# A change to a kernel

A Trainium2 kernel in raw Bass. Each change is traced through the code before it is run; then its result is given, and at the end why.

## The inputs

The reference program's inputs, by name, type and shape:

~~~text
x: float32 [2048, 64]
adj: int32 [2048, 2048]
L0_gnn_W: float32 [64, 64]
L0_gnn_a: float32 [128, 1]
L1_gnn_W: float32 [64, 64]
L1_gnn_a: float32 [128, 1]
L2_gnn_W: float32 [2, 64, 64]
L2_gnn_lin_w: float32 [2, 128, 32]
L2_gnn_lin_b: float32 [2, 32]
L2_gnn_attn: float32 [2, 32, 1]
L2_gnn_mlp_w: float32 [192, 64]
L2_gnn_mlp_b: float32 [64]
L3_gnn_w_k: float32 [64, 8]
L3_gnn_w_q: float32 [64, 8]
~~~

## The kernel

This version passes the check below. Parts that the changes do not touch are left out, as marked.

~~~python
import math
from contextlib import ExitStack
import concourse.bass as bass
from concourse import mybir
P = 128
N = 2048
F = 64
NB = N // P
CH = 1024
NCH = N // CH
CB = CH // P
HB = CB // 2
BANK = 512
U = 4
GAT = 4
EMB = 8
# ... lines 17 to 21 left out
SPAN = WIN * EXPS * 128 * (1 - 2.0 ** -12)
SLOPE = 0.2
PARTS = 3
KR = PARTS * PARTS * EMB
# ... lines 26 to 32 stand in the diff
    _at += _width
WIDTH = _at
def program(nc, xT_d, cst_d, adjT_d, out_d):
    f32, bf16, f8 = mybir.dt.float32, mybir.dt.bfloat16, mybir.dt.float8e4
# ... lines 37 to 39 left out
    with ctx:
        def sb(name, shape, dt=f32):
            return ctx.enter_context(nc.sbuf_tensor(name, shape, dt))
        def ps(name, shape):
            return ctx.enter_context(nc.psum_tensor(name, shape, f32))
        def sem(name):
            return ctx.enter_context(nc.semaphore(name))
# ... lines 47 to 53 left out
        wB = sb("wB", [P, N])
        aB = sb("aB", [P, N])
        KQ = wB[:].bitcast(bf16).rearrange("p (c t n) -> p c t n", c=NCH, t=2)
        accf = aB
        rowsum = aB[:].rearrange("p (c n) -> p c n", c=NCH)
        row3 = sb("row3", [PARTS, CH], bf16)
# ... lines 60 to 63 left out
        ident, center, pick = const("ident"), const("center"), const("pick")
        wt = const("wt").rearrange("p (l f) -> p l f", l=GAT)
        mw = const("mw").rearrange("p (t f) -> p t f", t=3)
        wkq, mb, win = const("wkq"), const("mb"), const("win")
        wTt = const("wTt")[0:F].rearrange("p (l k) -> p l k", l=GAT)
        av = const("av")[0:F].rearrange("p (l t) -> p l t", l=GAT)
# ... lines 70 to 73 left out
        ones3 = sb("ones3", [PARTS, P], bf16)
        onesf = sb("onesf", [P, F])
        onef2 = sb("onef2", [2, P])
        c16 = sb("c16", [P, P])
        mhalf = sb("mhalf", [P, CB])
        lnS = sb("lnS", [P, 1])
        cb = sb("cb", [P, 2])
        x = sb("x", [P, NCH, BANK])
        xq = sb("xq", [P, NCH, BANK])
        hq = sb("hq", [P, NCH, BANK])
        g = sb("g", [P, NCH, BANK])
        h0 = sb("h0", [P, NCH, BANK])
# ... lines 86 to 92 stand in the diff
        sq = sb("sq", [P, NCH, BANK])
        Wh = [sb(f"Wh{k}", [P, NB, F]) for k in range(2)]
        level = sb("level", [P, NB, WIN], bf16)
# ... lines 96 to 110 left out
        wS = sb("wS", [P, CB])
        r1 = sb("r1", [P, CB])
        r2 = sb("r2", [P, CB])
        w3 = sb("w3", [P, NB, PARTS], bf16)
        kq = sb("kq", [P, CB, 2, EMB])
        kqr = sb("kqr", [P, CB, 2, EMB])
        parts = sb("parts", [P, CB, 2, PARTS, EMB], bf16)
        Kst = sb("Kst", [P, CB, KPAD], bf16)
        Qst = sb("Qst", [P, CB, KPAD], bf16)
        vm = sb("vm", [P, CB])
        m3 = sb("m3", [P, CB, PARTS], bf16)
        seed = sb("seed", [P, 2])
        cg = h0
# ... lines 124 to 126 left out
        X = [ps(f"X{k}", [P, CH]) for k in range(2)]
        PROD = [ps(f"PROD{k}", [P, BANK]) for k in range(2)]
        S = ps("S", [P, BANK])
        M = ps("M", [P, BANK])
        EA = [M, S]
        EB = PROD
# ... lines 133 to 148 left out
        h_ready = sem("h_ready")
        var_psum = sem("var_psum")
        var_ready = sem("var_ready")
        r_ready = sem("r_ready")
# ... lines 153 to 157 left out
        wB_psum = sem("wB_psum")
        wB_ready = sem("wB_ready")
# ... lines 160 to 162 left out
        vext_ready = sem("vext_ready")
        vrow_psum = sem("vrow_psum")
# ... lines 165 to 171 left out
        nv_ready = sem("nv_ready")
        x_written = sem("x_written")
        x_masked = sem("x_masked")
# ... lines 175 to 181 stand in the diff
        c2_psum = sem("c2_psum")
        cg_ready = sem("cg_ready")
        sq2_ready = sem("sq2_ready")
# ... lines 185 to 205 left out
        block = ctx.enter_context(nc.Block())
        N_C = 7
        def blocks(c, hh):
# ... lines 209 to 214 stand in the diff
            return slice(c * CH, (c + 1) * CH)
        def half_cols(c, hh):
            return slice(c * CH + hh * BANK, c * CH + (hh + 1) * BANK)
# ... lines 218 to 230 left out
        def _(pool):
            pool.memset(onesf[:], 1.0).then_inc(consts, 1)
            pool.memset(mhalf[:], -0.5).then_inc(consts, 1)
            pool.memset(ones3[:], 1.0).then_inc(consts, 1)
# ... lines 235 to 240 left out
            def inverse_root(dst, src):
                n_root[0] += 1
                pool.wait_ge(var_ready, n_root[0])
                pool.tensor_tensor(dst, src, mhalf[:], ALU.pow).then_inc(r_ready, 1)
            def below_one(c):
                pool.tensor_scalar(xq[:, c, :], x[:, c, :], -1.0, None, ALU.add).then_inc(xq_ready, 1)
            def mix_terms(c):
                pool.wait_ge(h0_ready, c + 1)
                pool.tensor_scalar(hq[:, c, :], h0[:, c, :], SLOPE, None, ALU.mult).then_inc(hq_ready, 1)
                pool.tensor_scalar(xq[:, c, :], h0[:, c, :], SLOPE, -(1 - SLOPE), ALU.mult, ALU.add).then_inc(xq_ready, 1)
            def part_of(t, c):
                return t[:, CB * c:CB * (c + 1)]
# ... lines 253 to 260 left out
                        pool.wait_ge(x_new, c + 1)
                        below_one(c)
            for c in range(NCH):
# ... lines 264 to 270 stand in the diff
            act.dma_start(cst[:], cst_d).then_inc(ld_c, 16)
            act.wait_ge(consts, N_C)
            def square(n):
                act.wait_ge(d_psum, n + 1)
                act.activation(sq[:, n % 2, :], EA[n % 2][:], ACT.Square).then_inc(sq_ready, 1)
            def w_row(n):
                act.wait_ge(wrow_psum, n + 1)
                act.activation(row3[:], EB[n % 2][:].bitcast(bf16)[0:PARTS, :], ACT.Copy).then_inc(wrow_ready, 1)
            def w_broadcast(n):
# ... lines 280 to 286 stand in the diff
                for c in range(NCH):
                    act.activation(aB[:, cols(c)], X[c][:], ACT.Identity, bias=nv[:, 1:2],
                                   scale=nv[:, 0:1]).then_inc(nv_ready, 1)
# ... lines 290 to 292 left out
                if t >= U:
                    act.wait_ge(p_free, (t - U) // 2 + 1)
                act.activation(prob[:, t % U, :], X[t % 2][:], ACT.Exp, bias=v2[l % 2][:, k:k + 1]).then_inc(p_ready, 1)
# ... lines 296 to 301 stand in the diff
                    ins = act.activation(eo[:], o[:], ACT.Exp)
                else:
                    ins = act.activation(eo[:], o[:], ACT.Exp, bias=lnS[:, 0:1])
                ins.then_inc(e_ready, 1)
            def centred_copy(c):
                act.wait_ge(c2_psum, c + 1)
                act.activation(cg[:, c, :], EB[c][:], ACT.Copy).then_inc(cg_ready, 1)
                act.activation(sq[:, c, :], EB[c][:], ACT.Square).then_inc(sq2_ready, 1)
            def kq_rows(c):
                act.wait_ge(kT_psum, c + 1)
                for t in range(2):
                    act.activation(KQ[0:KPAD, c, t, :], bank(c, t)[:].bitcast(bf16)[0:KPAD, :],
                                   ACT.Copy).then_inc(kT_ready, 1)
            for n in range(NCH):
                square(n)
            for n in range(NCH):
                w_row(n)
                w_broadcast(n)
            for b in range(NB):
                act.wait_ge(adj_ready, b + 1)
                act.activation(adj[:, b, :], nadj[:, b, :], ACT.Identity, bias=1.0,
# ... lines 323 to 354 stand in the diff
            kq_rows(1)
            def max_row(c):
                act.wait_ge(mrow_psum, c + 1)
                act.activation(KQ[KPAD:KPAD + PARTS, c, 0, :], (M, S)[c][:].bitcast(bf16)[0:PARTS, :],
                               ACT.Copy).then_inc(mrow_ready, 1)
# ... lines 360 to 363 left out
            def turned(n):
                act.wait_ge(zT_psum, n + 1)
                q, c = n // NCH, n % NCH
                new = Y[q % 2][:, CB * c:CB * (c + 1), :].rearrange("p (h b) f -> p b h f", h=2)
                act.activation(new, (S, M)[n % 2][:].rearrange("p (b h f) -> p b h f", b=HB, h=2),
                               ACT.Copy).then_inc(y_ready, 1)
# ... lines 370 to 380 left out
        def _(pe):
            pe.wait_ge(consts, N_C)
            pe.wait_ge(ld_c, 16)
            for l in range(2):
                for t in range(2):
                    pe.matmul(M[0:F, 2 * l + t:2 * l + t + 1], lwT[:, l, t * F:(t + 1) * F],
                              atv[:, l:l + 1], start=True, stop=True)
                last = pe.matmul(M[:, 8 + l:9 + l], lbv[:, l:l + 1].broadcast_to([32, P]), atv[:, l:l + 1],
# ... lines 389 to 391 left out
            for l in range(GAT):
                last = pe.matmul(M[:, 16 + 2 * l:18 + 2 * l], wTt[:, l, :], av[:, l, :], start=True, stop=True)
# ... lines 394 to 396 left out
            def centre(n):
                if n >= 2:
                    pe.wait_ge(x_new, n - 1)
                pe.matmul(EA[n % 2][:], center, x[:, n % 2, :], start=True, stop=True).then_inc(d_psum, 1)
            def column_sums(c, at):
                for b in range(CB):
                    hh, bb = b // HB, b % HB
                    last = pe.matmul(bank(c, hh)[:, at + bb:at + bb + 1], sq[feat(hh), c, bb * P:(bb + 1) * P],
                                     onesf[feat(hh), 0:1], start=True, stop=True)
# ... lines 406 to 410 left out
            def features(n):
                lf, c = n // 2, n % 2
                src = g if lf < 3 else h1
                if lf < 3:
                    pe.wait_ge(g_ready, n + 1)
                    pe.wait_ge(var_ready, n + 1)
                else:
                    pe.wait_ge(h_ready, c + 1)
                for b in range(CB):
                    hh, bb = b // HB, b % HB
                    last = pe.matmul(bank(c, hh)[:, bb * (F + 2):(bb + 1) * (F + 2)], src[feat(hh), c, bb * P:(bb + 1) * P],
                                     wt[feat(hh), lf, :], start=True, stop=True)
                last.then_inc(wh_psum, 1)
            def w_rows(n):
                c = n % 2
                pe.wait_ge(w3_ready, n + 1)
                for b in range(CB):
                    last = pe.transpose(EB[c][:].bitcast(bf16)[0:PARTS, b * P:(b + 1) * P], w3[:, CB * c + b, :], identb[:])
                last.then_inc(wrow_psum, 1)
            def w_broadcast(n):
# ... lines 431 to 437 stand in the diff
                for b in range(CB):
                    hh, bb = b // HB, b % HB
                    col = rr[:, CB * c + b:CB * c + b + 1].broadcast_to([P, F])
                    last = pe.matmul(EB[c][feat(hh), bb * P:(bb + 1) * P], col, ident, start=True, stop=True)
                last.then_inc(rb_psum, 1)
            def value_range(l):
                pe.wait_ge(vext_ready, l + 1)
                pe.transpose(M[0:2, 0:P], vext[:], ident).then_inc(vrow_psum, 1)
                pe.wait_ge(diag_ready, l + 1)
                pe.matmul(M[:, 0:2], onef2[:], diag2[:], start=True, stop=True).then_inc(range_psum, 1)
            def top_levels(l):
                pe.wait_ge(level_ready, l + 1)
                for jb in range(NB):
                    if l == 0:
                        pe.wait_ge(adj8_ready, jb + 1)
                    for q in range(4):
                        last = pe.matmul(M[WIN * q:WIN * (q + 1), :], level[:, jb, :],
                                         adj[:, jb, q * BANK:(q + 1) * BANK], start=jb == 0, stop=jb == NB - 1)
                last.then_inc(top_psum, 1)
                pe.wait_ge(code_ready, l + 1)
                for q in range(4):
                    rows = slice(WIN * q, WIN * (q + 1))
                    last = pe.matmul(X[q // 2][:, (q % 2) * BANK:(q % 2 + 1) * BANK], c16[rows, :], code[rows, :],
                                     start=True, stop=True)
                last.then_inc(nv_psum, 1)
            def mask(l, c, k):
                t = NB * (NCH * l + c) + k
                pe.wait_ge(x_written, t + 1)
                for hh in range(2):
                    last = pe.matmul(X[t % 2][:, hh * BANK:(hh + 1) * BANK], bigI[:], nadj[:, k, half_cols(c, hh)],
                                     start=False, stop=True, skip_group_check=True)
                last.then_inc(x_masked, 1)
            def products(l, c, k):
                t = NB * (NCH * l + c) + k
                pe.wait_ge(p_ready, t + 1)
                for hh in range(2):
                    pe.matmul(PROD[c][feat(hh), :], Wh[l % 2][:, k, :], prob[:, t % U, hh * BANK:(hh + 1) * BANK],
                              start=k == 0, stop=k == NB - 1)
            def sums(l, c, k):
                t = NB * (NCH * l + c) + k
                if k == 1 and t > 1:
                    pe.wait_ge(s_copied, NCH * l + c)
                for strip in range(4):
                    tile, hh = t - 1 + strip // 2, strip % 2
                    last = pe.matmul(S[32 * strip:32 * strip + 32, :], onesf[:, 0:32],
                                     prob[:, tile % U, hh * BANK:(hh + 1) * BANK], start=k == 1, stop=k == NB - 1)
# ... lines 484 to 496 stand in the diff
            def centre_mlp(c):
                pe.wait_ge(x_new, 2 * 2 + c + 1)
# ... lines 499 to 505 stand in the diff
                pe.wait_ge(sq2_ready, c + 1)
                column_sums(c, 0)
                for b in range(CB):
                    hh, bb = b // HB, b % HB
                    last = pe.matmul(bank(c, hh)[:, 16 + bb * 2 * EMB:16 + (bb + 1) * 2 * EMB],
                                     cg[feat(hh), c, bb * P:(bb + 1) * P], wkq[feat(hh), :], start=True, stop=True)
                last.then_inc(kq_psum, 1)
            def first_turn(c):
                for bb in range(HB):
                    last = pe.transpose(X[c][:, bb * P:(bb + 1) * P], cg[:, c, bb * P:(bb + 1) * P], ident)
                last.then_inc(y0_psum, 1)
            def key_rows(c):
                pe.wait_ge(kst_ready, c + 1)
                for t, st in enumerate((Kst, Qst)):
                    for b in range(CB):
                        last = pe.transpose(bank(c, t)[:].bitcast(bf16)[0:KPAD, b * P:(b + 1) * P], st[:, b, :], identb[:])
# ... lines 522 to 528 left out
            for n in range(NCH):
                features(n)
            for n in range(NCH):
# ... lines 532 to 595 stand in the diff
            pe.wait_ge(sq_ready, 8)
            pe.wait_ge(g_ready, 8)
            column_sums(1, 300).then_inc(var_psum, 1)
            centre_again(1)
            keys(1)
# ... lines 601 to 603 left out
            def score(s, c, jb, depth):
                for hh in range(2):
                    pe.matmul(X[s % 2][:, hh * BANK:(hh + 1) * BANK], bigI[:], nadj[:, jb, half_cols(c, hh)],
                              start=True, stop=False)
                for hh in range(2):
                    last = pe.matmul(X[s % 2][:, hh * BANK:(hh + 1) * BANK],
                                     KQ[0:depth, jb // CB, 1, (jb % CB) * P:(jb % CB + 1) * P],
                                     KQ[0:depth, c, 0, hh * BANK:(hh + 1) * BANK], start=False, stop=True)
                last.then_inc(s_ready, 1)
            def max_columns(c):
                pe.wait_ge(max_done, NB * (c + 1))
                for b in range(CB):
                    last = pe.transpose(PROD[b // HB][:, (b % HB) * P:(b % HB + 1) * P],
                                        accf[:, c * CH + b * P:c * CH + (b + 1) * P], ident)
                last.then_inc(maxT_psum, 1)
            def max_rows(c):
                pe.wait_ge(m3_ready, c + 1)
                for b in range(CB):
                    last = pe.transpose((M, S)[c][:].bitcast(bf16)[0:PARTS, b * P:(b + 1) * P], m3[:, b, :], identb[:])
# ... lines 623 to 636 left out
            def propagate(out, c, src, jb):
                for hh in range(2):
                    last = pe.matmul(out[feat(hh), :], src[:, jb, :], att[c][:, jb, hh * BANK:(hh + 1) * BANK],
# ... lines 640 to 689 left out
        def _(dve):
            steps = [0]
            def link(ins):
                steps[0] += 1
                ins.then_inc(dve_step, 1)
                dve.wait_ge(dve_step, steps[0])
            def signal(ins, s, value):
                ins.then_inc(s, 1)
                dve.wait_ge(s, value)
# ... lines 699 to 709 left out
            def variance(c, count):
# ... lines 711 to 716 left out
                ins.then_inc(var_ready, 1)
            def features(n):
                lf, c = n // 2, n % 2
                dst = uv[lf % 2]
                dve.wait_ge(wh_psum, n + 1)
                if lf < 3:
                    dve.wait_ge(r_ready, n + 1)
                for hh in range(2):
                    raw = bank(c, hh)[:, 0:HB * (F + 2)].rearrange("p (b f) -> p b f", f=F + 2)
                    b = blocks(c, hh)
                    if lf < 3:
                        ins = dve.tensor_tensor(dst[:, b, :], raw[:, :, F:F + 2], bcast(rr[:, b], 2), ALU.mult)
                    else:
                        ins = dve.tensor_copy(dst[:, b, :], raw[:, :, F:F + 2])
                    link(ins)
            def feature_rows(n):
                lf, c = n // 2, n % 2
                for hh in range(2):
                    raw = bank(c, hh)[:, 0:HB * (F + 2)].rearrange("p (b f) -> p b f", f=F + 2)
                    b = blocks(c, hh)
                    if lf < 3:
                        ins = dve.tensor_tensor(Wh[lf % 2][:, b, :], raw[:, :, 0:F], bcast(rr[:, b], F), ALU.mult)
                    else:
                        ins = dve.tensor_copy(Wh[lf % 2][:, b, :], raw[:, :, 0:F])
                    ins.then_inc(wh_ready, 1)
                u = uv[lf % 2][:, CB * c:CB * (c + 1), 0]
                if lf < 2:
                    link(dve.tensor_scalar(wS[:], u, -(1 - SLOPE), None, ALU.mult))
                else:
                    link(dve.tensor_scalar(wS[:], u, cb[:, lf - 2:lf - 1], -(1 - SLOPE), ALU.add, ALU.mult))
                signal(split(wS[:], [w3[:, CB * c:CB * (c + 1), k] for k in range(PARTS)]), w3_ready, n + 1)
            def value_levels(l):
# ... lines 749 to 752 left out
                dve.tensor_scalar(v8[par][:], v, 1 - SLOPE, None, ALU.mult)
                dve.tensor_scalar(v2[par][:], v, SLOPE, None, ALU.mult)
                dve.wait_ge(vrow_psum, l + 1)
                link(dve.tensor_reduce(rowx[:], M[0:2, 0:P], AX.X, ALU.max))
                dve.tensor_scalar(diag2[:], ident[0:2, 0:2], rowx[:], None, ALU.mult).then_inc(diag_ready, 1)
                dve.wait_ge(range_psum, l + 1)
                link(dve.tensor_copy(rng[:, 0:2], M[:, 0:2]))
                link(dve.tensor_scalar(rng[:, 2:3], rng[:, 0:1], rng[:, 1:2], 1e-30, ALU.add, ALU.max))
                link(dve.tensor_scalar(rng[:, 2:3], rng[:, 2:3], 1.0 / SPAN, None, ALU.mult))
                link(dve.reciprocal(rng[:, 3:4], rng[:, 2:3]))
                link(dve.tensor_scalar(vz[:], v, rng[:, 1:2], rng[:, 3:4], ALU.add, ALU.mult))
                link(dve.tensor_tensor(gridz[:], vz[:].unsqueeze(2).broadcast_to([P, NB, WIN]),
                                       win.unsqueeze(1).broadcast_to([P, NB, WIN]), ALU.add))
                dve.tensor_scalar(level[:].bitcast(i16), gridz[:], 0.0, float(TOP), ALU.max,
                                  ALU.min).then_inc(level_ready, 1)
                dve.tensor_scalar(nv[:, 0:1], rng[:, 2:3], -1.0, None, ALU.mult)
                dve.tensor_scalar(nv[:, 1:2], rng[:, 2:3], float(LOW * WIN), rng[:, 1:2], ALU.mult,
                                  ALU.add).then_inc(nv_param, 1)
            def top_codes(l):
                dve.wait_ge(top_psum, l + 1)
                dve.tensor_scalar(code, M[:].bitcast(i32), float(LOW * 2 ** 16), float(TOP * 2 ** 16), ALU.max,
                                  ALU.min).then_inc(code_ready, 1)
            def target_rows(l, c):
                dve.wait_ge(nv_ready, NCH * l + c + 1)
                dve.wait_ge(wB_ready, 2 * (2 * l + c + 1))
                a, w = aB[:, cols(c)], wB[:, cols(c)]
                link(dve.scalar_tensor_tensor(tbuf, a, SLOPE, w, ALU.mult, ALU.subtract))
                link(dve.tensor_tensor(a, a, tbuf, ALU.min))
            def exponents(l, c, k):
                t = NB * (NCH * l + c) + k
                if k >= 2 or c:
                    dve.wait_ge(p_ready, t - 1)
                elif k == 1:
# ... lines 786 to 796 stand in the diff
                base = x[:, c, :] if l < 2 else hq[:, c, :]
                dst = (x, x, h1, h2)[l][:, c, :]
                dve.wait_ge(xq_ready, min(n, 4 + c) + 1)
                if l >= 2:
                    dve.wait_ge(hq_ready, c + 1)
                link(dve.scalar_tensor_tensor(t1[:], o[:], s, base, ALU.mult, ALU.add))
                dve.wait_ge(e_ready, n + 1)
                link(dve.scalar_tensor_tensor(eo[:], eo[:], s, xq[:, c, :], ALU.min, ALU.add))
                ins = dve.tensor_tensor(dst, t1[:], eo[:], ALU.max)
                if l < 2:
                    signal(ins, x_new, n + 1)
                else:
                    signal(ins, h_ready, n - 3)
            def input_rows(c):
                dve.wait_ge(rb_psum, c + 1)
                signal(dve.tensor_tensor(h0[:, c, :], g[:, c, :], EB[c][:], ALU.mult), h0_ready, c + 1)
            def mlp_rows(c):
                dve.wait_ge(mlp_psum, c + 1)
                for hh in range(2):
                    ins = dve.scalar_tensor_tensor(x[feat(hh), c, :], bank(c, hh)[feat(hh), :], mb[feat(hh), :],
                                                   x[feat(hh), c, :], ALU.add, ALU.add)
                    if hh == 0:
                        link(ins)
# ... lines 820 to 826 stand in the diff
                b = slice(CB * c, CB * (c + 1))
# ... lines 828 to 834 stand in the diff
                for hh in range(2):
                    raw = bank(c, hh)[:, 16:16 + HB * 2 * EMB].rearrange("p (b e) -> p b e", e=2 * EMB)
                    bb = blocks(c, hh)
                    half = slice(HB * hh, HB * (hh + 1))
                    dve.tensor_tensor(kq[:, half, 0, :], raw[:, :, 0:EMB], bcast(ffk[:, bb], EMB), ALU.mult)
                    link(dve.tensor_tensor(kq[:, half, 1, :], raw[:, :, EMB:], bcast(ff[:, bb], EMB), ALU.mult))
                link(dve.tensor_copy(parts[:, :, :, 0, :], kq[:]))
                link(dve.tensor_tensor(kqr[:], kq[:], parts[:, :, :, 0, :], ALU.subtract))
                link(dve.tensor_copy(parts[:, :, :, 1, :], kqr[:]))
                link(dve.tensor_tensor(kqr[:], kqr[:], parts[:, :, :, 1, :], ALU.subtract))
                link(dve.tensor_copy(parts[:, :, :, 2, :], kqr[:]))
                if c:
                    dve.wait_ge(kT_psum, c)
                Ks = Kst[:, :, 0:KR].rearrange("p n (a r) -> p n a r", a=PARTS)
                Qs = Qst[:, :, 0:KR].rearrange("p n (a b e) -> p n a b e", a=PARTS, b=PARTS)
                for t in range(PARTS):
                    dve.tensor_copy(Ks[:, :, t, :], parts[:, :, 0, :, :].rearrange("p n a e -> p n (a e)"))
                    ins = dve.tensor_copy(Qs[:, :, :, t, :], parts[:, :, 1, :, :])
                signal(ins, kst_ready, c + 1)
            def first_rows(c):
                dve.wait_ge(y0_psum, c + 1)
                b = slice(CB * c, CB * (c + 1))
                new = Y[1][:, b, :].rearrange("p (h b) f -> p b h f", h=2)
                old = X[c][:, 0:BANK].rearrange("p (b h f) -> p b h f", b=HB, h=2)
                scale = ff[:, b].rearrange("p (h b) -> p b h", h=2).unsqueeze(3).broadcast_to([P, HB, 2, F])
                dve.tensor_tensor(new, old, scale, ALU.mult).then_inc(y0_ready, 1)
            dve.wait_ge(consts, N_C)
            dve.wait_ge(ld_c, 16)
            dve.tensor_copy(identb[:], ident).then_inc(dve_const, 1)
            dve.tensor_scalar(bigI[:], ident, BIG, None, ALU.mult).then_inc(dve_const, 1)
            dve.wait_ge(pe_prep, 1)
            dve.tensor_copy(cb[:], M[:, 8:10])
            dve.tensor_copy(av[:, 2:4, :], M[0:F, 0:4].rearrange("p (l t) -> p l t", l=2)).then_inc(prep_ready, 1)
            dve.wait_ge(pe_prep, 2)
            dve.tensor_copy(wt[:, :, F:F + 2],
                            M[:, 16:16 + 2 * GAT].rearrange("p (l t) -> p l t", l=GAT)).then_inc(prep_ready, 1)
# ... lines 871 to 880 left out
            for n in range(NCH):
                features(n)
                feature_rows(n)
            for l in range(GAT):
                value_levels(l)
# ... lines 886 to 921 stand in the diff
                    clip(2 * l + 3, 2 * l + 4, 2 * l + 4)
# ... lines 923 to 936 stand in the diff
            def column_max(c):
                dve.wait_ge(maxT_psum, c + 1)
                for b in range(2):
                    ins = dve.tensor_reduce(vm[:, HB * b:HB * (b + 1)], PROD[b][:].rearrange("p (b n) -> p b n", b=HB),
                                            AX.X, ALU.max)
                link(ins)
                link(dve.tensor_scalar(vm[:], vm[:], -1.0, None, ALU.mult))
                if c:
                    dve.wait_ge(mrow_psum, c)
                signal(split(vm[:], [m3[:, :, k] for k in range(PARTS)]), m3_ready, c + 1)
            for s in range(NCH * NB):
                c = s // NB
                dve.wait_ge(s_ready, s + 1)
                signal(dve.tensor_tensor(accf[:, cols(c)], accf[:, cols(c)], X[s % 2][:], ALU.max), max_done, s + 1)
# ... lines 951 to 957 stand in the diff
                q, c = n // NCH, n % NCH
                dve.wait_ge(q_psum, n + 1)
                if n > 1:
                    dve.wait_ge(zT_psum, n - 1)
                src = PROD[c][:] if q % 2 == 0 else X[1][:, c * BANK:(c + 1) * BANK]
                ins = dve.tensor_tensor(z[n % 2], src, recB[c], ALU.mult)
                signal(ins, z_ready, n + 1)
                if q != 2:
                    coef = (1.0, 0.5, 0, 1.0 / 6.0)[q]
                    ins = dve.scalar_tensor_tensor(x[:, c, :], z[n % 2], coef, x[:, c, :], ALU.mult, ALU.add)
                    if q == 3:
                        ins.then_inc(out_ready, 1)
                    else:
                        link(ins)
            dve.wait_ge(maxT_psum, NCH)
            for c in range(NCH):
                link(dve.memset(rowsum[:, c, :], 0.0))
                for k in range(NB):
                    dve.wait_ge(a_ready, NB * c + k + 1)
                    ins = dve.tensor_tensor(rowsum[:, c, :], rowsum[:, c, :], att[c][:, k, :], ALU.add)
                    if k < NB - 1:
                        link(ins)
# ... lines 980 to 989 stand in the diff
    import numpy as np
    import concourse.bacc as bacc
    from concourse.bass_utils import run_bass_kernel_spmd
    a = {k: np.asarray(v) for k, v in inputs.items()}
    w = np.stack([a["L0_gnn_W"], a["L1_gnn_W"], a["L2_gnn_W"][0], a["L2_gnn_W"][1]])
    cst = np.zeros((P, WIDTH), dtype=np.float32)
    def put(name, value, rows=slice(None)):
        at, width = CONST[name]
# ... lines 998 to 1006 stand in the diff
        wide = np.zeros((F, GAT, F + 2), dtype=np.float32)
        wide[:, :, 0:F] = w.transpose(1, 0, 2)
        put("wt", wide.reshape(F, -1), rows)
        put("mw", a["L2_gnn_mlp_w"].reshape(3, F, F).transpose(1, 0, 2).reshape(F, -1), rows)
        put("wkq", np.concatenate([a["L3_gnn_w_k"], a["L3_gnn_w_q"]], axis=1), rows)
        put("mb", a["L2_gnn_mlp_b"].reshape(F, 1), rows)
    put("win", LOW - np.arange(WIN) * (EXPS * 128))
    wT = w.transpose(2, 0, 1)
    put("wTt", np.concatenate([wT, wT], axis=2).reshape(F, -1), slice(0, F))
    av = np.zeros((F, GAT, 2), dtype=np.float32)
    for l, name in enumerate(("L0_gnn_a", "L1_gnn_a")):
        av[:, l, :] = a[name].reshape(2, F).T
    put("av", av.reshape(F, -1), slice(0, F))
# ... lines 1020 to 1022 left out
    arrays = {
        "xT": a["x"].reshape(NCH, 2, BANK, F).transpose(0, 1, 3, 2).reshape(NCH, P, BANK),
# ... lines 1025 to 1027 left out
    arrays = {"in_" + k: np.ascontiguousarray(v) for k, v in arrays.items()}
# ... lines 1029 to 1031 left out
    out = nc.dram_tensor("out", (NCH, P, BANK), mybir.dt.float32, kind="ExternalOutput").ap()
# ... lines 1033 to 1035 left out
    return outT.reshape(NCH, 2, F, BANK).transpose(0, 1, 3, 2).reshape(N, F)
~~~

## The check

Each version is built for the chip and then run in the instruction-level simulator with its race detector on. The run must end, and the outputs must be finite and agree with the reference within bounds. A version can fail by a data race, a semaphore race, a deadlock, NaN or inf, wrong values, a read of memory that it has not written, or a refusal by the build. The simulator fills memory that was never written with NaN and refuses most reads of bytes that still belong to an earlier tile. The race detector takes semaphore waits and drains, with what follows from them, as order. Queue order serves between TensorE's matmuls and transposes, except in the row-tile case below; on another engine it does not order a compute instruction's write after an earlier compute instruction's read, whatever the distance. It also counts as data races, when nothing orders them, two engines on one PSUM bank and 32-partition quadrant, reads included; two matmuls from different row tiles of one tiling mode into one bank and quadrant; and two Pool instructions in which different Q7 cores both read or both write the same 16 partitions, the cores being counted from each operand's start partition. A wait on an engine's compute instruction covers its earlier compute instructions. Most reads of SBUF or PSUM bytes last written under another tensor's name are refused, padding included.

## Change 1, to the kernel above

~~~diff
--- before.py
+++ after.py
@@ -26,7 +26,7 @@
 KPAD = 96
 CONST = {}
 _at = 0
-for _name, _width in (("ident", P), ("center", P), ("pick", P), ("wt", GAT * (F + 2)), ("mw", 3 * F), ("wkq", 2 * EMB),
+for _name, _width in (("ident", P), ("center", P), ("pick", 2), ("wt", GAT * (F + 2)), ("mw", 3 * F), ("wkq", 2 * EMB),
                       ("mb", 1), ("win", WIN), ("wTt", GAT * P), ("av", GAT * 2), ("lwT", 2 * P), ("atv", 2),
                       ("lbv", 2)):
     CONST[_name] = (_at, _width)
@@ -86,7 +86,8 @@
         h1 = sb("h1", [P, NCH, BANK])
         h2 = g
         sS = sb("sS", [P, BANK])
-        rec = sb("rec", [P, BANK])
+        pS = sb("pS", [P, BANK])
+        rec8 = sb("rec8", [P, CB])
         o = sb("o", [P, BANK])
         eo = sb("eo", [P, BANK])
         t1 = sS
@@ -175,7 +176,10 @@
         p_ready = sem("p_ready")
         p_free = sem("p_free")
         s_copied = sem("s_copied")
+        p_copied = sem("p_copied")
         sum_psum = sem("sum_psum")
+        rec_ready = sem("rec_ready")
+        rec_psum = sem("rec_psum")
         o_ready = sem("o_ready")
         e_ready = sem("e_ready")
         mlp_psum = sem("mlp_psum")
@@ -209,6 +213,8 @@
             return slice(CB * c + HB * hh, CB * c + HB * (hh + 1))
         def bank(c, hh):
             return (EA, EB)[hh][c]
+        def row_bank(n, hh):
+            return bank(n % 2, hh) if n < NCH else (M, EB[n % 2])[hh]
         def feat(hh):
             return slice(F * hh, F * (hh + 1))
         def cols(c):
@@ -264,7 +270,6 @@
                 mix_terms(c)
             for c in range(NCH):
                 inverse_root(part_of(rr, c), part_of(var, c))
-            for c in range(NCH):
                 inverse_root(part_of(ff, c), part_of(var, c))
         @block.scalar
         def _(act):
@@ -280,7 +285,7 @@
                 c = n % 2
                 act.wait_ge(wB_psum, n + 1)
                 for hh in range(2):
-                    act.activation(wB[:, half_cols(c, hh)], bank(c, hh)[:], ACT.Copy).then_inc(wB_ready, 1)
+                    act.activation(wB[:, half_cols(c, hh)], row_bank(n, hh)[:], ACT.Copy).then_inc(wB_ready, 1)
             def shift_rows(l):
                 act.wait_ge(nv_psum, l + 1)
                 act.wait_ge(nv_param, l + 1)
@@ -296,6 +301,7 @@
             def sum_copy(l, c):
                 act.wait_ge(p_free, (NCH * l + c + 1) * NB // 2)
                 act.activation(sS[:], S[:], ACT.Copy).then_inc(s_copied, 1)
+                act.activation(pS[:], PROD[c][:], ACT.Copy).then_inc(p_copied, 1)
             def elu_exp(l, c):
                 act.wait_ge(o_ready, NCH * l + c + 1)
                 if l < 2:
@@ -323,32 +329,33 @@
                                saturate=False).then_inc(adj8_ready, 1)
             for l in range(GAT):
                 shift_rows(l)
+                if l:
+                    w_row(2 * l + 1)
                 for k in range(NB):
                     exponential(l, 0, k)
+                    if k == 3 and l:
+                        w_broadcast(2 * l + 1)
                 for k in range(NB):
                     exponential(l, 1, k)
-                    if k == 2:
+                    if k == 1:
                         sum_copy(l, 0)
                     if k == 5:
                         elu_exp(l, 0)
-                    if k == 8 and l < 2:
+                    if k == 9 and l < 2:
                         square(2 * l + 2)
-                    if k == 10 and l == 3:
+                    if k == 11 and l == 3:
                         square(2 * GAT - 2)
                     if k == 14:
                         if l < 3:
                             w_row(2 * l + 2)
                         else:
                             centred_copy(0)
-                    if k == 15 and l < 3:
-                        w_broadcast(2 * l + 2)
                 sum_copy(l, 1)
+                if l < 3:
+                    w_broadcast(2 * l + 2)
                 elu_exp(l, 1)
                 if l < 2:
                     square(2 * l + 3)
-                if l < 3:
-                    w_row(2 * l + 3)
-                    w_broadcast(2 * l + 3)
             square(2 * GAT - 1)
             centred_copy(1)
             kq_rows(0)
@@ -431,7 +438,7 @@
                 c = n % 2
                 pe.wait_ge(wrow_ready, n + 1)
                 for hh in range(2):
-                    last = pe.matmul(bank(c, hh)[:], ones3[:], row3[:, hh * BANK:(hh + 1) * BANK], start=True, stop=True)
+                    last = pe.matmul(row_bank(n, hh)[:], ones3[:], row3[:, hh * BANK:(hh + 1) * BANK], start=True, stop=True)
                 last.then_inc(wB_psum, 1)
             def root_broadcast(c):
                 pe.wait_ge(wB_ready, 2 * (4 + c + 1))
@@ -484,13 +491,22 @@
                 last.then_inc(p_free, 1)
             def total(l, c):
                 pe.wait_ge(s_copied, NCH * l + c + 1)
-                pe.matmul(EA[c][:], pick, sS[:], start=True, stop=True).then_inc(sum_psum, 1)
+                for bb in range(HB):
+                    last = pe.matmul(EA[c][:, 2 * bb:2 * bb + 2], sS[:, bb * P:(bb + 1) * P], pick, start=True, stop=True)
+                last.then_inc(sum_psum, 1)
+            def reciprocal_rows(l, c):
+                pe.wait_ge(rec_ready, NCH * l + c + 1)
+                for bb in range(HB):
+                    for hh in range(2):
+                        col = rec8[:, 2 * bb + hh:2 * bb + hh + 1].broadcast_to([P, F])
+                        last = pe.matmul(EA[c][feat(hh), bb * P:(bb + 1) * P], col, ident, start=True, stop=True)
+                last.then_inc(rec_psum, 1)
             def mlp(c):
                 pe.wait_ge(o_ready, NCH * 3 + c + 1)
-                for hh in range(2):
-                    for k, src in enumerate((h0, h1, h2)):
-                        if k == 2 and hh == 0:
-                            pe.wait_ge(h_ready, NCH + c + 1)
+                for k, src in enumerate((h0, h1, h2)):
+                    if k == 2:
+                        pe.wait_ge(h_ready, NCH + c + 1)
+                    for hh in range(2):
                         last = pe.matmul(bank(c, hh)[feat(hh), :], mw[feat(hh), k, :], src[feat(hh), c, :],
                                          start=k == 0, stop=k == 2)
                 last.then_inc(mlp_psum, 1)
@@ -499,7 +515,7 @@
                 pe.matmul(EA[c][:], center, x[:, c, :], start=True, stop=True).then_inc(d_psum, 1)
             def centre_again(c):
                 pe.wait_ge(g_ready, 6 + c + 1)
-                pe.wait_ge(var_ready, 6 + c + 1)
+                pe.wait_ge(var_ready, 7 + 2 * c)
                 pe.matmul(EB[c][:], center, g[:, c, :], start=True, stop=True).then_inc(c2_psum, 1)
             def keys(c):
                 pe.wait_ge(cg_ready, c + 1)
@@ -532,64 +548,73 @@
                 w_rows(n)
                 w_broadcast(n)
             for l in range(GAT):
-                value_range(l)
+                if l == 0:
+                    value_range(0)
                 top_levels(l)
+                if l:
+                    w_rows(2 * l + 1)
                 if l == 2:
-                    for c in range(NCH):
-                        root_broadcast(c)
+                    root_broadcast(0)
                 pe.wait_ge(nv_ready, NCH * (l + 1))
                 mask(l, 0, 0)
                 mask(l, 0, 1)
                 for c in range(NCH):
-                    for k in range(NB):
-                        if k == 0 and l == 2:
+                    for p in range(NB // 2):
+                        k = 2 * p
+                        if p == 0 and l == 2:
                             pe.wait_ge(h0_ready, c + 1)
                         products(l, c, k)
-                        if k % 2:
-                            sums(l, c, k)
-                        if k + 2 < NB:
+                        products(l, c, k + 1)
+                        if p < NB // 2 - 1:
                             mask(l, c, k + 2)
+                            mask(l, c, k + 3)
                         elif c == 0:
-                            mask(l, 1, k + 2 - NB)
+                            mask(l, 1, 0)
+                            mask(l, 1, 1)
+                        sums(l, c, k + 1)
                         if c == 0:
+                            if p == 0 and l:
+                                w_broadcast(2 * l + 1)
+                            if p == 2 and l == 2:
+                                root_broadcast(1)
                             continue
-                        if k == 2:
+                        if p == 0:
                             total(l, 0)
+                        if p == 1:
+                            reciprocal_rows(l, 0)
                         if l < 2:
-                            if k == 6:
+                            if p == 3:
                                 centre(2 * l + 2)
-                            if k == 9:
+                            if p == 4:
                                 variances(2 * l + 2, 300)
-                            if k == 10:
+                        if l < 3:
+                            if p == 5:
                                 features(2 * l + 2)
-                        if l == 2 and k == 7:
-                            features(2 * l + 2)
-                        if l < 3:
-                            if k == 12:
+                            if p == 6:
                                 w_rows(2 * l + 2)
-                            if k == 14:
+                            if p == 7:
                                 w_broadcast(2 * l + 2)
                         else:
-                            if k == 6:
+                            if p == 3:
                                 mlp(0)
-                            if k == 8:
+                            if p == 4:
                                 centre_mlp(0)
-                            if k == 10:
+                            if p == 5:
                                 pe.wait_ge(sq_ready, 7)
                                 pe.wait_ge(g_ready, 7)
                                 column_sums(0, 300).then_inc(var_psum, 1)
-                            if k == 12:
+                            if p == 6:
                                 centre_again(0)
-                            if k == 15:
+                            if p == 7:
                                 keys(0)
                 total(l, 1)
+                reciprocal_rows(l, 1)
                 if l < 2:
                     centre(2 * l + 3)
                     variances(2 * l + 3, 300)
                 if l < 3:
                     features(2 * l + 3)
-                    w_rows(2 * l + 3)
-                    w_broadcast(2 * l + 3)
+                    value_range(l + 1)
             first_turn(0)
             mlp(1)
             centre_mlp(1)
@@ -786,11 +811,15 @@
                     dve.wait_ge(nv_ready, NCH * (l + 1))
                 dve.scalar_tensor_tensor(X[t % 2][:], wB[:, cols(c)], v8[l % 2][:, k:k + 1], aB[:, cols(c)], ALU.max,
                                          ALU.add).then_inc(x_written, 1)
+            def reciprocals(l, c):
+                n = NCH * l + c
+                dve.wait_ge(sum_psum, n + 1)
+                dve.reciprocal(rec8[:], EA[c][:, 0:CB]).then_inc(rec_ready, 1)
             def normalised(l, c):
                 n = NCH * l + c
-                dve.wait_ge(sum_psum, n + 1)
-                link(dve.reciprocal(rec[:], EA[c][:]))
-                signal(dve.tensor_tensor(o[:], PROD[c][:], rec[:], ALU.mult), o_ready, n + 1)
+                dve.wait_ge(rec_psum, n + 1)
+                dve.wait_ge(p_copied, n + 1)
+                signal(dve.tensor_tensor(o[:], pS[:], EA[c][:], ALU.mult), o_ready, n + 1)
             def activated(l, c):
                 n = NCH * l + c
                 s = 1.0 if l < 2 else 1 - SLOPE
@@ -820,7 +849,7 @@
                 signal(ins, x_new, 2 * 2 + c + 1)
             def norms(c):
                 dve.wait_ge(kq_psum, c + 1)
-                dve.wait_ge(r_ready, 6 + NCH)
+                dve.wait_ge(r_ready, 7 + 2 * c)
                 for hh in range(2):
                     b = blocks(c, hh)
                     link(dve.tensor_tensor(var[:, b], bank(c, hh)[:, 0:HB], rr[:, b], ALU.mult))
@@ -828,7 +857,7 @@
                 link(dve.tensor_tensor(var[:, b], var[:, b], rr[:, b], ALU.mult))
                 dve.tensor_scalar(var[:, b], var[:, b], 1e-24, None, ALU.max).then_inc(var_ready, 1)
             def keys(c):
-                dve.wait_ge(r_ready, 6 + NCH + c + 1)
+                dve.wait_ge(r_ready, 8 + 2 * c)
                 b = slice(CB * c, CB * (c + 1))
                 link(dve.tensor_tensor(ff[:, b], ff[:, b], rr[:, b], ALU.mult))
                 link(dve.tensor_scalar(ffk[:, b], ff[:, b], 1.0 / math.sqrt(EMB), None, ALU.mult))
@@ -886,36 +915,42 @@
                 if l == 0:
                     for b in range(2, NB):
                         convert(b)
+                else:
+                    feature_rows(2 * l + 1)
                 top_codes(l)
                 if l == 2:
-                    for c in range(NCH):
-                        input_rows(c)
+                    input_rows(0)
                 target_rows(l, 0)
                 for k in range(NB):
                     exponents(l, 0, k)
                     if k == 8:
                         target_rows(l, 1)
+                    if k == 10 and l == 2:
+                        input_rows(1)
                 for k in range(NB):
                     exponents(l, 1, k)
-                    if k == 5:
+                    if k == 4:
+                        reciprocals(l, 0)
+                    if k == 6:
                         normalised(l, 0)
                     if k == 7:
                         activated(l, 0)
                     if l < 2:
                         if k == 10:
                             clip(2 * l + 2, 2 * l + 3, 2 * l + 3)
-                        if k == 11:
+                        if k == 12:
                             variance(0, 2 * l + 3)
-                    if k == 13 and l < 3:
+                    if k == 14 and l < 3:
                         features(2 * l + 2)
                         feature_rows(2 * l + 2)
                     if l == 3:
-                        if k == 9:
+                        if k == 10:
                             mlp_rows(0)
-                        if k == 11:
+                        if k == 12:
                             clip(0, 7, 7)
-                        if k == 13:
+                        if k == 14:
                             variance(0, 7)
+                reciprocals(l, 1)
                 normalised(l, 1)
                 activated(l, 1)
                 if l < 2:
@@ -923,14 +958,15 @@
                     variance(1, 2 * l + 4)
                 if l < 3:
                     features(2 * l + 3)
-                    feature_rows(2 * l + 3)
+            norms(0)
             mlp_rows(1)
             clip(1, 8, 8)
             variance(1, 8)
-            for c in range(NCH):
-                norms(c)
-                keys(c)
-                first_rows(c)
+            keys(0)
+            norms(1)
+            first_rows(0)
+            keys(1)
+            first_rows(1)
             dve.memset(accf[:], -BIG).then_inc(accf_clear, 1)
             dve.memset(KQ[KPAD:KPAD + PARTS, :, 1, :], 1.0).then_inc(accf_clear, 1)
             dve.wait_ge(accf_clear, 2)
@@ -951,7 +987,7 @@
                 if s == NB + 5:
                     column_max(0)
             column_max(1)
-            def reciprocals(c):
+            def row_reciprocals(c):
                 dve.wait_ge(rowsum_psum, c + 1)
                 link(dve.reciprocal(recB[c], (M, X[0])[c][:, 0:BANK]))
             def scaled(n):
@@ -980,10 +1016,10 @@
                     else:
                         signal(ins, rowsum_ready, c + 1)
                     if c and k == 4:
-                        reciprocals(0)
+                        row_reciprocals(0)
                     if c and k == 5:
                         scaled(0)
-            reciprocals(1)
+            row_reciprocals(1)
             for n in range(1, 4 * NCH):
                 scaled(n)
 def kernel(**inputs):
@@ -998,9 +1034,9 @@
         cst[rows, at:at + width] = value
     put("ident", np.eye(P))
     put("center", np.kron(np.eye(2), np.eye(F) - 1.0 / F))
-    pick = np.zeros((P, P))
+    pick = np.zeros((P, 2))
     for strip in range(4):
-        pick[32 * strip, F * (strip % 2):F * (strip % 2 + 1)] = 1.0
+        pick[32 * strip, strip % 2] = 1.0
     put("pick", pick)
     for hh in range(2):
         rows = slice(F * hh, F * (hh + 1))
~~~

### Trace

1. Hunks in order.
- `pick` becomes two columns. `rec` is replaced by `pS` and `rec8`. Semaphores `p_copied`, `rec_ready` and `rec_psum` are added, with `row_bank`.
- Pool interleaves the `rr` and `ff` roots.
- ACT: `w_broadcast` reads `row_bank`, `sum_copy` also copies `PROD[c]`, and the schedule moves.
- PE: `total` is reshaped and `reciprocal_rows` added. `mlp` is reordered, `centre_again` has a new count, and the loop runs over pairs. `w_rows` and `w_broadcast` of odd n move into the next layer; `value_range` moves earlier.
- DVE: `reciprocals`/`normalised` are split, `feature_rows(2l+1)` and `input_rows(1)` are deferred, and the tail is reordered with new `r_ready` counts.
- Host: `pick` is refilled.

2. Arithmetic of the new normalisation. `S` strips 0..3 hold (even tile, hh 0), (even, 1), (odd, 0), (odd, 1). `pick[32*strip, strip % 2] = 1` gives `EA[:, 2bb+hh]` as the sum for column hh*512+bb*128+p. That is 8 columns, and `EA[c][:, 0:CB]` reads 8. `reciprocal_rows` takes column `2*bb+hh`, broadcasts it over 64 lhsT columns and multiplies by `ident`, so `EA[feat(hh), bb*128+n]` is rec8[n]. All 128x512 elements are written before `normalised` reads them. The multiply has `pS` in SBUF and `EA` in PSUM, one PSUM input. Values agree.

3. Space: `pS` equals the removed `rec`, `rec8` adds 32 bytes, `pick` frees 504. Total shrinks. Whether a left-out line still names `rec` (the definition of `recB` is not shown) cannot be decided here.

4. Is `PROD[0]` overwritten before `pS` is copied? `total` waits `s_copied`, which precedes the second copy. The next PE writer of `PROD[0]` is `variances(2l+2)`, after `centre` waited x_new 2l+1, for l<2. For l=2 it is `features(6)`, waiting h_ready 1; for l=3 it is `mlp(0)`, waiting o_ready 7. Each comes after `dve.wait_ge(p_copied, n + 1)`. For c=1: x_new 2l+2, h_ready 2, o_ready 8. Ordered.

5. `pS` and `sS` reuse. ACT writes them for (l,1) after p_free; DVE read and wrote them (`t1 = sS`) at k=6 and 7, before later `x_written`, which leads through masks and products to that p_free. For (l+1,0) the same path holds. `rec8` is rewritten only after DVE waited `rec_psum`.

6. Bank M, odd broadcast, l=1, n=3: `row_bank` gives M and PROD[1]. DVE last read M in `top_codes`, and PE waited `code_ready`. PROD[1] was read by `feature_rows(3)`, then w3_ready 4, then `w_rows(3)`; ACT's `w_row` read closes through wrow_ready 4. ACT copies both banks at k=3. The next M writer is `total(1,0)`, waiting an s_copied that ACT increments later. The next PROD[1] writer is `products(1,1,0)` behind p_ready, or for l=2 `root_broadcast(1)` behind wB_ready 12. Closed.

7. Even broadcast, n=2l+2: M and PROD[0] at p=7. Earlier `features(2l+2)` data in them was read before w3_ready. ACT reads after `sum_copy(l,1)`. `value_range(l+1)` writes M after vext_ready, which DVE gives after `activated(l,1)` waited e_ready, and ACT's elu follows its M read. No collision. In between, PE writes only S and PROD[1].

8. Deferred `feature_rows(2l+1)` reads S and PROD[1] while PE uses M. The first S write of the new layer is `sums(l,0,1)`, far after `code_ready`, and `top_codes` follows `feature_rows`. `Wh` blocks 8..15 are ordered before products by w3_ready. `rr` of c=1 is not replaced until a later var_ready.

9. `row3` and `wB`. ACT order is w_row 2, w_broadcast 2, w_row 3, w_broadcast 3, and so on to 7, each w_broadcast waiting `wB_psum` before the next row write. Counts: `target_rows(l,0)` needs 2(2l+1), given at the end of layer l-1; `target_rows(l,1)` at k=8 needs 2(2l+2), given at k=3. The old `wB` columns of c=1 were last read before nv_param, which `shift_rows` waits.

10. Deadlock, c=0: at p=0 PE issues masks 2 and 3, then sums 1, then w_broadcast needing wrow_ready; ACT does `w_row` before its exponentials. ACT at k=3 needs mask 3 and then wB_psum, both issued at p=0. At l=2, p=2, wB_ready 12 follows from that; DVE at k=10 needs rb_psum 2; `products(2,1,0)` needs h0_ready 2. No cycle.

11. Deadlock, c=1, first trips. `sums(l,1,1)` needs s_copied, given after exponential 1, whose mask was issued at p=7 of c=0. DVE k=4 needs sum_psum from p=0. PE p=1 needs x_written of 5, after DVE's `reciprocals`, then rec_ready. DVE k=6 needs rec_psum from p=1; ACT k=5 waits o_ready from there; DVE k=7 waits e_ready. p=3 `centre` needs x_new from k=7. Runs.

12. Middle and last trips. Square at k=9 needs d_psum from p=3; clip is at k=10; variances at p=4; DVE variance at k=12, which mask 13 of p=5 follows. `features` at p=5 serves DVE k=14. Mask 15 of p=6 comes after `feature_rows`; `w_rows` at p=6 serves ACT at k=14; products 15 follow. For l=3: mlp p=3, rows k=10, centre p=4, square k=11, clip k=12, sums p=5, variance k=14, centre_again p=6, ACT k=14, keys p=7. Each producer is before its consumer. The body of `clip` is left out; its arguments keep their counts.

13. Prob slots: exponential t needs p_free of (t-4)//2+1. For tile k+3 that is pair p-1, whose sums PE issued one trip earlier. Fine.

14. Tail counts. var_ready: variance(0)=7, norms(0)=8, variance(1)=9, norms(1)=10. Pool runs rr0, ff0, rr1, ff1 against 7, 8, 9, 10. `norms` waits 7 and 9, `keys` 8 and 10, `centre_again` 7 and 9. DVE order norms(0), variance(1), keys(0), norms(1) meets them. `keys(1)` waits kT_psum 1 after kst_ready 1; lines 601 to 603 of PE are left out, but those calls depend on nothing later in DVE than first_rows.

15. Row tiles: `mlp` alternates feat(0) into bank(c,0) and feat(1) into bank(c,1), different banks, so the groups stay separate and no two row tiles share a bank. `reciprocal_rows` uses K=128 with two column tiles, and its `start=True` writes accumulate nothing. The K=3 broadcast follows K=128 work in its banks.

16. Weighing: no fault found in the printed lines. The riskiest access is ACT's read of `PROD[c]` after `s_copied`'s increment; it closes by `dve.wait_ge(p_copied, n + 1)` ahead of every PE rewrite. What remains is unseen use of `rec` and the unseen aliases. The forecast is a pass.

Verdict before the run: it passes the check (chance of passing: 82 in 100).

### Result

The version passed the check. It also gave the right result on a Trainium2 chip.

## Why change 1 passed

A near version failed with a data race:

~~~text
PsumBankConflict: PSUM bank conflict (core 0): Activation READ(M) and the earlier PE WRITE(M) both use PSUM bank 7, partitions 0-31, and nothing orders them: the earlier instruction is PE instruction #65 and engine Activation is only synchronized with PE instructions through #64.
Prior Instruction I-833 :  PE Matmult wait:S[vext_ready]>=1 out=[dt.float32@M_set:[[512, 2], [1, 128]]] in=[dt.float32@cst_set:[[1543, 128], [1, 128]], dt.float32@vext_set:[[2, 128], [1, 2]]] start_tensor_calc=True stop_tensor_calc=True is_transpose=True tile_size=(128, 32) tile_position=(0, 0)  update:S[vrow_psum]++1
[cut]
~~~

From that version to this one:

~~~diff
--- before.py
+++ after.py
@@ -214,4 +214,6 @@
         def bank(c, hh):
             return (EA, EB)[hh][c]
+        def row_bank(n, hh):
+            return bank(n % 2, hh) if n < NCH else (M, EB[n % 2])[hh]
         def feat(hh):
             return slice(F * hh, F * (hh + 1))
@@ -284,5 +286,5 @@
                 act.wait_ge(wB_psum, n + 1)
                 for hh in range(2):
-                    act.activation(wB[:, half_cols(c, hh)], (M, EB[c])[hh][:], ACT.Copy).then_inc(wB_ready, 1)
+                    act.activation(wB[:, half_cols(c, hh)], row_bank(n, hh)[:], ACT.Copy).then_inc(wB_ready, 1)
             def shift_rows(l):
                 act.wait_ge(nv_psum, l + 1)
@@ -437,5 +439,5 @@
                 pe.wait_ge(wrow_ready, n + 1)
                 for hh in range(2):
-                    last = pe.matmul((M, EB[c])[hh][:], ones3[:], row3[:, hh * BANK:(hh + 1) * BANK], start=True, stop=True)
+                    last = pe.matmul(row_bank(n, hh)[:], ones3[:], row3[:, hh * BANK:(hh + 1) * BANK], start=True, stop=True)
                 last.then_inc(wB_psum, 1)
             def root_broadcast(c):
@@ -514,5 +516,5 @@
             def centre_again(c):
                 pe.wait_ge(g_ready, 6 + c + 1)
-                pe.wait_ge(var_ready, 6 + c + 1)
+                pe.wait_ge(var_ready, 7 + 2 * c)
                 pe.matmul(EB[c][:], center, g[:, c, :], start=True, stop=True).then_inc(c2_psum, 1)
             def keys(c):
~~~

The easiest place to break is the reuse of bank M after the prologue's broadcasts. After `w_broadcast(1)`, PE issues `value_range(0)`. Its transpose into `M[0:2, 0:P]` waits only on `vext_ready`, and DVE reaches `value_levels(0)` without any printed wait on ACT's `wB` copies.

In the near version `(M, EB[c])[hh]` put broadcast 1 in M as well. ACT's wait on `wB_psum` covers PE only through that broadcast. The message shows this: ACT READ(M) is synchronized through #64, while #65 is the transpose waiting `vext_ready` >= 1 and updating `vrow_psum`. That the ACT instruction is the copy for n=1 is likely, since the message prints only its engine and tensor.

`return bank(n % 2, hh) if n < NCH else (M, EB[n % 2])[hh]` moves broadcast 1 to S and PROD[1]. Broadcast 0 still uses M, but ACT reads it before `w_row(1)`. PE's `pe.wait_ge(wrow_ready, n + 1)` with n=1 therefore orders that read before the transpose. S is next written by layer 0's `sums`, behind `nv_ready`, which ACT raises later. The other line that differs, the `var_ready` count in `centre_again`, plays no part in this message. With the new DVE order, the old count of 8 at c=1 would be met by `norms(0)`, before `variance(1)`; the new count of 9 waits for `variance(1)`.

For n >= 2, even broadcasts are read before the ELU exponential that DVE awaits. Odd ones are read before the `s_copied` that `total` awaits. The deciding rule, that two engines on one bank and quadrant need an order, is in the message and in the Trainium skill's PSUM page.

The trace in hindsight. The forecast was right. Steps 6 and 7 decided most of it: they order M for `w_broadcast(2l+1)` and `w_broadcast(2l+2)`. Neither covers n=0 and n=1, and n=1 is the only broadcast for which `row_bank` differs from the near version, so the line that prevents the shown race was never tested. Step 16 instead named the `PROD[c]` copy as riskiest; its closure by `p_copied` holds.

One sentence of step 15 is false: the K=3 broadcast does not always follow K=128 work in its banks. For even n the last work in M, and for n=1 the last work in S, is `features(n)`, which reads `src[feat(hh), ...]` with K=64. The conclusion stands, because DVE reads that work behind `wh_psum` before it raises the `w3_ready` that `w_rows(n)` awaits.

Step 3 left open unseen uses of `rec`; the pass settles that for the build and run. Step 7 relied on the left-out start of `value_levels`, step 12 on the left-out body of `clip`, and step 14 on PE lines left out before `score`.

To carry over. When a rewritten loop helper moves a result to another PSUM bank, also trace its prologue calls. For each one, find the wait that orders the reader before the next PE write to that bank, beyond the wait for the data itself.
